# A change to a kernel

A Trainium2 kernel in raw Bass. Each change is traced through the code before it is run; then its result is given, and at the end why.

## The inputs

From the reference program:

~~~python
kernel_name = 'mk_seq_preln_d1_jaxref_r4_8b9ab8'
~~~

The reference program's inputs, by name, type and shape:

~~~text
L0_attn_x: float32 [2, 1024, 512]
L0_attn_Wq: float32 [512, 64]
L0_attn_Wk: float32 [512, 64]
L0_attn_Wv: float32 [512, 128]
L0_attn_Wo: float32 [128, 512]
L0_attn_Wb: float32 [512, 64]
L0_attn_bb: float32 [64]
L0_attn_Wd: float32 [512, 64]
L0_attn_bd: float32 [64]
L0_ffn_w1: float32 [1408, 512]
L0_ffn_w2: float32 [1408, 512]
L0_ffn_w3: float32 [512, 1408]
~~~

## The kernel

This version passes the check below. Parts that the changes do not touch are left out, as marked.

~~~python
import concourse.bass as bass
from concourse import mybir
from contextlib import ExitStack
class Steps:
    def __init__(self):
        self.n = 0
    def next(self):
        self.n += 1
        return self.n
def build_gated_delta_ternary_ffn(nc, x, Wq, Wk, Wv, Wo, Wb, bb, Wd, bd, w1, w2, w3, out):
    f32, f16, u32 = mybir.dt.float32, mybir.dt.float16, mybir.dt.uint32
    ALU, ACT, AX = mybir.AluOpType, mybir.ActivationFunctionType, mybir.AxisListType
    B, T, D = x.shape
    K, V, H = Wq.shape[1], Wv.shape[1], w1.shape[0]
    P = 128
    C = T // P
    DT, HT = D // P, H // P
    G = C // 2
    NL = 7
# ... lines 20 to 23 left out
    WN = HT * D
# ... lines 25 to 27 left out
    FAST = (2, 3)
    HP = 2 * P
# ... lines 30 to 32 left out
    assert B == 2 and 2 * K == P and V == P and DT == 4 and XS * D ** 0.5 < 65504 and XS_FAST * (8 * D) ** 0.5 < 65504 and HS * D < 65504
# ... lines 34 to 38 left out
    with ctx:
# ... lines 40 to 45 left out
        x_sb = sb("x_sb", [P, B, C, D])
# ... lines 47 to 49 left out
        w12T, w3T = sb("w12T", [P, 2 * DT, H], f16), sb("w3T", [P, HT, D], f16)
        w_proj = sb("w_proj", [P, 3, DT, P])
        wqk, wbd, wv = (w_proj[:, n, :, :] for n in range(3))
        wo = sb("wo", [P, D])
        bias = sb("bias", [P, 2])
        store = sb("store", [P, C, 6 * P])
        X = sb("X", [P, NL, 2 * P])
        tot = sb("tot", [P, 2, P])
        tmk = sb("tmk", [P, 2, 2 * 2 * P])
        x_all = sb("x_all", [P, 3, B, D])
        xn = x_all[:, 0:2, :, :]
        x_wide = x_all[:, 1:3, :, :].rearrange("p a b d -> p (a b d)")
        xsum = x_wide[:, 0:4 * HP].rearrange("p (n d) -> p n d", n=4)
        xn2_flat = x_wide[:, 4 * HP:8 * HP]
        xs = sb("xs", [P, B, 2, D], f16)
        xnT = sb("xnT", [P, 2, DT, B, P])
        stats, stats2 = sb("stats", [P, C, B, 6]), sb("stats2", [P, C, B, 6])
        mv, mv2 = sb("mv", [P, C, B, 2]), sb("mv2", [P, C, B, 2])
# ... lines 68 to 74 left out
        mask = sb("mask", [P, NL, P // 2])
# ... lines 76 to 80 left out
        q12 = sb("q12", [P, QS, 2, D], f16)
        spare = xn[:, 0, :, :].rearrange("p b d -> p (b d)").bitcast(f16).rearrange("p (s d) -> p s d", d=D)
# ... lines 83 to 86 left out
        S = sb("S", [P, V])
        oT = sb("oT", [P, B, P])
# ... lines 89 to 104 left out
        flat_N = [w_proj16[:, n * 6 * HP:(n + 1) * 6 * HP] for n in range(2)]
# ... lines 106 to 108 left out
        split_S = [f.rearrange("p (n s d) -> p n s d", n=4, s=2) for f in flat_S]
# ... lines 110 to 113 left out
        u2_kept = nat[2][:, 3 * H:3 * H + 2 * HP].rearrange("p (s n) -> p s n", s=2)
        u3_kept = nat[2][:, 3 * H + 2 * HP:3 * H + 3 * HP]
# ... lines 116 to 131 left out
        resid_ready = sem("resid_ready")
# ... lines 133 to 154 left out
        stats2_ready, rstd2_ready, xn2_ready = sem("stats2_ready"), sem("rstd2_ready"), sem("xn2_ready")
        xhi_ready, xlo0_ready, xlo1_ready, xT_in = (sem("xhi_ready"), sem("xlo0_ready"), sem("xlo1_ready"),
# ... lines 157 to 160 left out
        sums_ready, T_ready = sem("sums_ready"), sem("T_ready")
# ... lines 162 to 192 left out
        for l in range(NL):
# ... lines 194 to 197 left out
            n = P // 2 ** (l + 1)
            at = 2 * (2 * P - P // 2 ** l * 2)
            return tmk[:, c % 2, at:at + 4 * n]
        def scratch(c):
            return (scratch_front if c < GATED else scratch_late)[c % 2]
        def turned(c):
            return xnT[:, c % 2, :, :, :]
        def t_bank(c, b):
            return bank[b]
        def z_bank(c):
            return bank[2]
        def wo_bank(c, b):
            return bank[b] if c == 0 else pab[b]
        def sums_at(which):
            return (lev, pd)[which][:, ABS[which]]
        UNITS = HT + DT
        LAST = (G - 1, DT - 1)
        PE_AFTER = {"levels": (2, 7), "o": (4, 9), "wo": (5, 10)}
        DVE_AFTER = {"chain0": (0, 5), "chain1": (0, 5), "masks": (2, 7), "state": (4, 9),
                     "resid": (5, 11), "norm2": (5, 11), "apply": (6, 12), "xlo": (7, 12)}
# ... lines 218 to 242 stand in the diff
        R12_AT = {0: (7,), 1: (8,)}
        R12_POOL, R3_POOL = (9, 10), (4, 5, 6, 7)
        R3_AT = {2: (0, 1), 3: (2, 3)}
        EXPS_AT = {(0, 11): (4, 5), (0, 13): (6,), (1, 12): (7,)}
        T_AT = {2: (3,), 3: (2,), 4: (4,), HT: (1,)}
        GATES_AT = {(0, 11): (4,), (0, 12): (5,), (0, 14): (6,), (1, 13): (7,)}
        R3_CUT = (0, 5 * P, H)
        def tile(c, b):
            return x_sb[:, b, c, :]
        def xT(g):
            at = WN + g * XT
            return w_nat[:, at:at + XT].bitcast(f16).rearrange("p (s t n) -> p s t n", s=2, t=DT)
        def xT_tile(c, b):
            at = 2 * (c % 2) + b
            return xT(c // 2)[:, :, :, at * P:(at + 1) * P].rearrange("p s t n -> p (s t) n")
        def xn2(b):
            return xn2_flat[:, (1 - b) * D:(2 - b) * D]
        def xT_S(g):
            at = WN + XS_AT[g][0]
            return w_nat[:, at:at + 4 * 2 * HP].bitcast(f16).rearrange("p (n s t m) -> p n s t m", n=4, s=2, t=2)
# ... lines 263 to 268 stand in the diff
            return XS_FAST if is_fast(c) else XS
        def fast_n(g, u):
            return FAST.index(g) * HT + u
        def bank_a(u):
            return (bank[2], pd)[u % 2]
        def bank_c(u):
            return bank[u % 2]
        def down_bank(g, n):
            if g in FAST:
                return (pd, bank[1], bank[0], pd, bank[2])[n]
            return bank[(2 * HT + n) % 3]
        def hid_at(g, part, j, m):
            at = (m % 2 * 2 + m // 2 if g in FAST else m) * P
            return hid[:, part, j, at:at + P]
        def tiles(ap):
            return ap.rearrange("p (t n) -> p t n", t=DT)
        carried = Steps()
        def carry_wait():
            n = carried.next()
            nc.vector.memset(idle[:, n - 1:n], 0.0)
        block = ctx.enter_context(nc.Block())
        @block.sync
        def _(sp_):
# ... lines 292 to 318 left out
            sp_.dma_start(wo[:, :], Wo).then_inc(wo_in, 16)
# ... lines 320 to 323 left out
            def turn_x(c):
                if is_fast(c):
# ... lines 326 to 329 left out
                    sp_.wait_ge(xlo0_ready, c + 1)
# ... lines 331 to 333 left out
                for b in range(B):
                    sp_.wait_ge((xlo0_ready, xlo1_ready)[b], c + 1)
# ... lines 336 to 348 left out
            def store_y(g, m):
                if (g, m) == LAST:
                    for h in range(2):
                        cols = slice(h * D // 2, (h + 1) * D // 2)
# ... lines 353 to 364 left out
            for g in range(G):
                for u in range(UNITS):
                    if g == 0:
                        for j in W12_AT.get(u, ()):
                            turn_w12(j)
                        for j in W3_AT.get(u, ()):
                            turn_w3(j)
                    for s, c in SP_AT.get((g, u), ()):
# ... lines 373 to 377 left out
        def _(pool):
            st = Steps()
            def link(ins):
                ins.then_inc(pool_steps, 1)
                pool.wait_ge(pool_steps, st.next())
            nc.gpsimd.memset(rconst[:, 0, :], LN_EPS)
            nc.gpsimd.memset(rconst[:, 1, :], -0.5)
            link(nc.gpsimd.memset(ident[:, :], 0.0))
# ... lines 386 to 388 left out
            def make_masks(levels):
                pool.wait_ge(filled, 1)
                for l in levels:
                    h, n = 2 ** l, P // 2 ** (l + 1)
                    m = level(mask[:, l, :], l)
                    link(nc.gpsimd.affine_select(out=m, in_=level(ones[:, 0:P // 2], l),
# ... lines 395 to 399 left out
            def rstd(c, n, mv, rs, scale, after=None):
                var = mv[:, c, :, 1]
                link(nc.gpsimd.tensor_tensor(ve[:, n, :], var, rconst[:, 0, :], ALU.add))
                link(nc.gpsimd.tensor_tensor(rs0[:, n, :], ve[:, n, :], rconst[:, 1, :], ALU.pow))
                link(nc.gpsimd.tensor_tensor(rs1[:, n, 0, :], rs0[:, n, :], rs0[:, n, :], ALU.mult))
                link(nc.gpsimd.tensor_tensor(rs1[:, n, 1, :], rs1[:, n, 0, :], ve[:, n, :], ALU.mult))
                link(nc.gpsimd.tensor_scalar(rs1[:, n, 0, :], rs1[:, n, 1, :], -0.5 * scale, 1.5 * scale,
                                             ALU.mult, ALU.add))
                return nc.gpsimd.tensor_tensor(rs[:, c, :], rs1[:, n, 0, :], rs0[:, n, :], ALU.mult)
            def norm(c):
                pool.wait_ge(stats_ready, steady(c) + 1)
                link(rstd(c, c, mv, rs, 1.0))
                nc.gpsimd.tensor_scalar(shift[:, c:c + 1], mv[:, c, 0, 0:1], rs[:, c, 0:1], -1.0,
                                        ALU.mult, ALU.mult).then_inc(rstd_ready, 1)
            def gates(c):
# ... lines 415 to 417 left out
                nc.gpsimd.tensor_scalar(s.z_pos, kept(c, 2, 3), bias[:, 1:2], 0.0, ALU.add, ALU.max)
                pool.wait_ge(z_ready, c + 1)
                pool.wait_ge(u_ready, c + 1)
                link(nc.gpsimd.tensor_tensor(s.sp[:, 0, :], s.u_1, s.e_d, ALU.subtract))
                link(nc.gpsimd.tensor_tensor(s.sp[:, 1, :], s.z_pos, s.z_ln, ALU.add))
                link(nc.gpsimd.tensor_tensor(s.sp[:, 1, :], s.sp[:, 1, :], s.sp[:, 0, :], ALU.subtract))
                link(nc.gpsimd.tensor_tensor(kept(c, 2, 3), s.sp[:, 1, :], kept(c, 1, 2), ALU.mult))
# ... lines 425 to 427 left out
            def fetch(c):
# ... lines 429 to 431 left out
                for l in range(NL):
# ... lines 433 to 435 left out
                    if l < NL - 1:
                        prod.then_inc(pool_steps, 1)
                    nc.gpsimd.tensor_copy(m[:, 0, :, 1], t[:, :, 0])
                    turn = nc.gpsimd.tensor_copy(m[:, 1, :, 0], t[:, :, 1])
                    if l < NL - 1:
                        pool.wait_ge(pool_steps, st.next())
                turn.then_inc(factors_ready, 1)
                nc.gpsimd.tensor_tensor(own[:, c % 2, :], kept(c, 0, 1), Gk(c, 0), ALU.mult).then_inc(own_ready, 1)
            def round12(j):
                for n in range(2):
                    at = nat[n][:, j * D:(j + 1) * D]
                    done = nc.gpsimd.tensor_scalar(at, at, inv[:, n:n + 1], ROUND, ALU.mult, ALU.add)
                done.then_inc(pool_rounded12, 1)
            def round3(k):
                t, h = k % DT, k // DT
                at = nat[2][:, t * H + R3_CUT[h]:t * H + R3_CUT[h + 1]]
                nc.gpsimd.tensor_scalar(at, at, inv[:, 2:3], ROUND, ALU.mult, ALU.add).then_inc(pool_rounded3, 1)
            def norm2(c):
                pool.wait_ge(stats2_ready, c + 1)
                rstd(c, C + c, mv2, rs2, scale_of(c)).then_inc(rstd2_ready, 1)
            def attn(s, c):
                if s == "fetch":
# ... lines 458 to 465 stand in the diff
                if c > 1:
                    pool.wait_ge(xT_in, 16 * B * (c - 1))
                if is_fast(c):
                    pool.wait_ge(xhi_ready, B * c + 2)
                    for n in range(4):
                        done = nc.gpsimd.tensor_tensor(split_S[c % 2][:, n, 1, :], xsum[:, n, :],
                                                       split_S[c % 2][:, n, 0, :], ALU.subtract)
                    done.then_inc(xlo0_ready, 1)
                    return
# ... lines 475 to 491 stand in the diff
                pool.wait_ge(lo_ready, g * HT + u - 1)
                pool.wait_ge(sig_b_ready, n + 1)
                pool.wait_ge(up_b_ready, n + 1)
                nc.gpsimd.tensor_tensor(hid32[:, u % 2, HP:2 * HP], sig[:, u % 2, HP:2 * HP], up[:, u % 2, HP:2 * HP],
                                        ALU.mult).then_inc(pool_hid, 1)
            def hidden_a(g, u):
                n = fast_n(g, u)
                pool.wait_ge(sig_a_ready, n + 1)
                pool.wait_ge(up_a_ready, n + 1)
                nc.gpsimd.tensor_tensor(hid32[:, u % 2, 0:HP], sig[:, u % 2, 0:HP], up[:, u % 2, 0:HP],
                                        ALU.mult).then_inc(pool_hid, 1)
            make_masks(range(3, NL))
            make_masks(range(0, 3))
            norm(2)
            gates(0)
            fetch(0)
            gates(1)
            norm(4)
            fetch(1)
            norm(5)
            norm(6)
            norm2(0)
            norm(7)
            xlo(0)
            xlo(1)
            gates(2)
            fetch(2)
            gates(3)
            for u in range(UNITS):
                for s, c in POOL_AT.get((0, u), ()):
                    if (s, c) != ("fetch", 2):
                        attn(s, c)
                if u == 3:
                    pool.wait_ge(steps_done, 2)
                    for j in R12_POOL:
                        round12(j)
                    for k in R3_POOL:
                        round3(k)
            gates(4)
            fetch(4)
            gates(5)
            gates(6)
# ... lines 534 to 540 stand in the diff
            for g in FAST:
                for k in range(HT + 2):
                    if k > 1:
                        hidden_a(g, k - 2)
                    for s, c in POOL_AT.get((g, k), ()):
                        attn(s, c)
                    if 1 <= k <= HT:
                        hidden_b(g, k - 1)
        @block.scalar
        def _(act):
            st = Steps()
            def link(ins):
                ins.then_inc(act_steps, 1)
                act.wait_ge(act_steps, st.next())
            for b in range(B):
                nc.scalar.dma_start(bias[half(b), 0:1], bb.rearrange("(k o) -> k o", o=1)).then_inc(bias_in, 16)
                nc.scalar.dma_start(bias[half(b), 1:2], bd.rearrange("(k o) -> k o", o=1)).then_inc(bias_in, 16)
            nc.scalar.preload_act_table_set("natural_log_exp_and_others")
            def evacuate_T(c):
                act.wait_ge(tile_T, 2 * c + 1)
                if c > 1:
# ... lines 562 to 569 left out
            def guess(c):
                for b in range(B):
                    root = rs0[:, c, b:b + 1]
                    act.wait_ge(var_ready, B * QUICK.index(c) + b + 1)
                    link(nc.scalar.activation(root, mv[:, c, b, 1:2], ACT.Ln, bias=rconst[:, 0, 0:1]))
                    nc.scalar.activation(root, root, ACT.Exp, scale=-0.5).then_inc(guess_ready, 1)
            def guess2(c):
                root = rs0[:, C + c, :]
                act.wait_ge(stats2_ready, c + 1)
                link(nc.scalar.activation(root, mv2[:, c, :, 1], ACT.Ln, bias=rconst[:, 0, 0:1]))
# ... lines 580 to 583 left out
            def apply(c):
# ... lines 585 to 596 left out
            def exps(c):
# ... lines 598 to 602 left out
                link(nc.scalar.activation(s.e_b, kept(c, 3, 4), ACT.Exp, scale=-1.0, bias=bias[:, 0:1]))
                link(nc.scalar.activation(s.e_d, s.z_abs, ACT.Exp, scale=-1.0))
# ... lines 605 to 613 left out
            def sign12(j):
# ... lines 615 to 620 left out
                for n in range(2):
                    done = nc.scalar.activation(q12[:, j % QS, n, :], nat[n][:, j * D:(j + 1) * D], ACT.Sign,
# ... lines 623 to 631 left out
                if j >= QS:
                    act.wait_ge(w3_in[j % QS], 16 * (j // QS))
                nc.scalar.activation(tiles(q3[:, j % QS, :]),
                                     nat[2].rearrange("p (t r) -> p t r", t=DT)[:, :, j * P:(j + 1) * P], ACT.Sign,
                                     bias=unround[:, 0:1]).then_inc(quantised3, 1)
            def attn(s, c):
                if s == "gt" and c < C - 1:
                    act.wait_ge(levels_done, c + 1)
                    nc.scalar.activation(GT[:, :].rearrange("p (b n) -> p b n", b=B), gt_at, ACT.Copy).then_inc(gt_ready, 1)
                if s == "oT":
                    act.wait_ge(o_done, c + 1)
                    if c > 0:
                        act.wait_ge(attn_done, c)
                    nc.scalar.activation(oT[:, :, :], oc[:, :].rearrange("p (b n) -> p b n", b=B)[:, :, 0:P],
                                         ACT.Copy).then_inc(oT_ready, 1)
                if s == "xhiN":
                    act.wait_ge(xT_in, 16 * B * (c - 1))
                    act.wait_ge(xn2_ready, B * c + 2)
                    nc.scalar.activation(split_N[c % 2][:, :, 0, :],
                                         xn2_flat[:, HP:4 * HP].rearrange("p (n d) -> p n d", n=3), ACT.Copy
                                         ).then_inc(xhi_ready, 1)
# ... lines 653 to 662 stand in the diff
                        act.wait_ge(tile_T, 2 * 7)
                    if c == 3:
                        for n in range(QS):
                            act.wait_ge(w3_in[n], 16 * len(range(n, HT, QS)))
                    for b in range(B):
                        act.wait_ge(xn2_ready, B * c + b + 1)
                        nc.scalar.activation(halves(c)[:, b, 0, :], xn2(b), ACT.Copy).then_inc(xhi_ready, 1)
            act.wait_ge(filled, 1)
            act.wait_ge(consts, 1)
            guess(0)
            evacuate_T(0)
            guess(1)
            zcopy(0)
            evacuate_T(1)
            act.wait_ge(bias_in, 64)
            link(nc.scalar.activation(bias[:, 0:1], bias[:, 0:1], ACT.Copy, scale=-1.0))
            exps(0)
            apply(2)
            vcopy(0)
            guess(3)
            zcopy(1)
# ... lines 684 to 691 left out
            attn("gt", 0)
            apply(4)
            absum(4)
            zcopy(3)
            attn("oT", 0)
# ... lines 697 to 699 left out
            attn("gt", 1)
# ... lines 701 to 703 left out
            apply(5)
            zcopy(4)
            attn("oT", 1)
# ... lines 707 to 710 left out
            apply(6)
            zcopy(5)
            evacuate_T(6)
            attn("xhi", 0)
            vcopy(5)
            guess2(1)
            apply(7)
            sign12(0)
            zcopy(6)
            attn("xhi", 1)
# ... lines 721 to 727 left out
            def group(g):
                for u in range(UNITS):
# ... lines 730 to 741 left out
                    for s, c in ACT_AT.get((g, u), ()):
                        attn(s, c)
                    if g == 0:
                        for j in W12_AT.get(u, ()):
                            sign12(j)
                        for j in W3_AT.get(u, ()):
# ... lines 748 to 750 left out
                    for c in EXPS_AT.get((g, u), ()):
                        exps(c)
            def seed(g, u):
# ... lines 754 to 759 left out
                nc.scalar.activation(bank_c(u)[:, 0:HP], bank_a(u)[:, 0:HP], ACT.Copy).then_inc(seeded, 1)
            def keep_u2(g, u):
# ... lines 762 to 765 left out
                nc.scalar.activation(u2_kept[:, u % 2, :], bank_a(u)[:, 0:HP], ACT.Copy, scale=HS / XS_FAST
                                     ).then_inc(u2_ready, 1)
            def keep_u3(g, u):
# ... lines 769 to 772 left out
                nc.scalar.activation(u3_kept[:, :], bank_a(u)[:, 0:HP], ACT.Copy, scale=HS / XS_FAST
                                     ).then_inc(u3_ready, 1)
            def sigmoid_a(g, u):
# ... lines 776 to 779 left out
                nc.scalar.activation(sig[:, u % 2, 0:HP], bank_c(u)[:, 0:HP], ACT.Sigmoid,
                                     scale=1.0 / XS_FAST).then_inc(sig_a_ready, 1)
            def sigmoid_b(g, u):
# ... lines 783 to 786 left out
                nc.scalar.activation(sig[:, u % 2, HP:2 * HP], bank_a(u)[:, 0:HP], ACT.Sigmoid,
# ... lines 788 to 793 left out
            def fast_group(g):
                for k in range(HT + 1):
# ... lines 796 to 801 left out
                    for s, c in ACT_AT.get((g, k), ()):
# ... lines 803 to 810 left out
                for u in range(HT + 1, UNITS):
                    for s, c in ACT_AT.get((g, u), ()):
                        attn(s, c)
            for g in range(G):
                if g in FAST:
# ... lines 816 to 819 left out
        def _(dve):
            st = Steps()
            def link(ins):
                ins.then_inc(dve_steps, 1)
                dve.wait_ge(dve_steps, st.next())
            def statistics(c, stats, mv, out_sem):
                carry_wait()
                for b in range(B):
                    done = nc.vector.bn_stats(stats[:, c, b, :], tile(c, b))
                link(done)
                carry_wait()
                for b in range(B):
                    done = nc.vector.bn_aggr(mv[:, c, b, :], stats[:, c, b, :])
                done.then_inc(out_sem, 1)
            def quick_norm2(c):
                dve.wait_ge(guess2_ready, 1)
                link(nc.vector.scalar_tensor_tensor(rs1[:, C + c, 0, :], mv2[:, c, :, 1], LN_EPS, rs0[:, C + c, :],
                                                    ALU.add, ALU.mult))
                link(nc.vector.scalar_tensor_tensor(rs1[:, C + c, 1, :], rs1[:, C + c, 0, :], -0.5 * XS,
                                                    rs0[:, C + c, :], ALU.mult, ALU.mult))
                nc.vector.scalar_tensor_tensor(rs2[:, c, :], rs1[:, C + c, 1, :], 1.5 * XS, rs0[:, C + c, :],
                                               ALU.add, ALU.mult).then_inc(rstd2_ready, 1)
            def quick_stats(c):
                for b in range(B):
                    dve.wait_ge(xb_in[c][b], 16)
                    carry_wait()
                    link(nc.vector.bn_stats(stats[:, c, b, :], tile(c, b)))
                    carry_wait()
                    nc.vector.bn_aggr(mv[:, c, b, :], stats[:, c, b, :]).then_inc(var_ready, 1)
            def quick_apply(c):
                for b in range(B):
                    guess, scaled, root = rs0[:, c, b:b + 1], rs1[:, c, 0, b:b + 1], rs1[:, c, 1, b:b + 1]
                    dve.wait_ge(guess_ready, B * QUICK.index(c) + b + 1)
                    link(nc.vector.scalar_tensor_tensor(scaled, mv[:, c, b, 1:2], LN_EPS, guess, ALU.add, ALU.mult))
                    link(nc.vector.scalar_tensor_tensor(root, scaled, -0.5, guess, ALU.mult, ALU.mult))
                    link(nc.vector.scalar_tensor_tensor(rs[:, c, b:b + 1], root, 1.5, guess, ALU.add, ALU.mult))
                    if c > 1:
                        dve.wait_ge(tile_T, 2 * c - 3 + b)
                    nc.vector.tensor_scalar(xn[:, c % 2, b, :], tile(c, b), mv[:, c, b, 0:1], rs[:, c, b:b + 1],
                                            ALU.subtract, ALU.mult).then_inc((xn0_ready, xn1_ready)[b], 1)
# ... lines 860 to 867 left out
            def apply(c):
# ... lines 869 to 871 left out
                nc.vector.tensor_scalar(xn[:, c % 2, 1, :], tile(c, 1), mv[:, c, 1, 0:1], rs[:, c, 1:2],
                                        ALU.subtract, ALU.mult).then_inc(xn1_ready, 1)
            def gates(c):
                s = scratch(c)
                dve.wait_ge(z_ready, c + 1)
                nc.vector.tensor_scalar(s.u_1, s.e_d, 1.0, -1.0, ALU.add, ALU.add).then_inc(u_ready, 1)
                link(nc.vector.tensor_scalar(s.e_b, s.e_b, 1.0, None, ALU.add))
                nc.vector.reciprocal(kept(c, 3, 4), s.e_b).then_inc(beta_ready, 1)
            def absum(i):
                n, q = i // QU, i % QU
                dve.wait_ge(w_in[n][q // 2], 16)
                return nc.vector.tensor_reduce(abs_part[:, n, q:q + 1], nat[n][:, q * SL:(q + 1) * SL], AX.X,
                                               ALU.add, apply_absolute_value=True)
            def sum_up(which):
                dve.wait_ge(abs_done, ABS_ACT_DONE[which])
                nc.vector.tensor_reduce(abs_sum[:, ABS[which]], abs_part[:, ABS[which], :], AX.X,
                                        ALU.add).then_inc(abs_summed, 1)
            def steps(which):
                dve.wait_ge(sums_spread, which + 1)
                link(nc.vector.tensor_scalar(gamma[:, ABS[which]], sums_at(which), 1.0 / (H * D), Q_EPS,
                                             ALU.mult, ALU.add))
                nc.vector.reciprocal(inv[:, ABS[which]], gamma[:, ABS[which]]).then_inc(steps_done, 1)
                dve.wait_ge(steps_done, which + 1)
            def round12(j):
                for n in range(2):
                    at = nat[n][:, j * D:(j + 1) * D]
                    done = nc.vector.tensor_scalar(at, at, inv[:, n:n + 1], ROUND, ALU.mult, ALU.add)
                done.then_inc(rounded12, 1)
            def round3(k):
                t, h = k % DT, k // DT
                at = nat[2][:, t * H + R3_CUT[h]:t * H + R3_CUT[h + 1]]
                nc.vector.tensor_scalar(at, at, inv[:, 2:3], ROUND, ALU.mult, ALU.add).then_inc(rounded3, 1)
            def chain(c, levels):
                for l in levels:
                    n, h = P // 2 ** (l + 1), 2 ** l
                    step = nc.vector.tensor_tensor(
                        FG(c, l + 1).rearrange("p (n h) -> p n h", h=h),
                        FG(c, l).rearrange("p (n h) -> p n h", h=h),
                        factors(c, l).unsqueeze(2).broadcast_to([P, 4 * n, h]), ALU.mult)
                    if l < NL - 1:
                        link(step)
                    else:
                        step.then_inc(chain_ready, 1)
            def attn(s, c):
                if s == "chain0":
                    dve.wait_ge(factors_ready, c + 1)
                    dve.wait_ge(stored, c + 1)
                    if c > 1:
                        dve.wait_ge(o_done, c)
                    chain(c, range(0, 4))
                if s == "chain1":
                    chain(c, range(4, NL))
                if s == "chainA":
# ... lines 925 to 949 stand in the diff
                    nc.vector.copy_predicated(
                        sc[:, :, :], ident[:, :].unsqueeze(1).broadcast_to([P, B, P]).bitcast(u32),
                        own_at.broadcast_to([P, B, P])).then_inc(scores_ready, 1)
                if s == "state" and c < C - 1:
                    dve.wait_ge(o_done, c + 1)
                    for b in range(B):
                        if c == 0:
                            done = nc.vector.tensor_copy(S[half(b), :], upd_at[half(b), :])
                        else:
                            done = nc.vector.scalar_tensor_tensor(
                                S[half(b), :], S[half(b), :], tot_of(c, NL)[half(b), :], upd_at[half(b), :],
                                ALU.mult, ALU.add)
                    done.then_inc(state_ready, 1)
                if s in ("resid", "resid0", "resid1"):
                    dve.wait_ge(attn_done, c + 1)
                    for b in {"resid": (0, 1), "resid0": (0,), "resid1": (1,)}[s]:
                        done = nc.vector.tensor_tensor(tile(c, b), tile(c, b), wo_bank(c, b)[:, :], ALU.add)
                    if s != "resid0":
                        done.then_inc(resid_ready, 1)
                if s == "norm2":
                    dve.wait_ge(resid_ready, c + 1)
                    statistics(c, stats2, mv2, stats2_ready)
                if s == "apply":
                    dve.wait_ge(rstd2_ready, c + 1)
                    if c > 0:
                        dve.wait_ge(xhi_ready, B * c)
                        dve.wait_ge(xlo0_ready, c)
                        dve.wait_ge(xlo1_ready, c)
                    for b in range(B):
                        nc.vector.tensor_scalar(xn2(b), tile(c, b), mv2[:, c, b, 0:1], rs2[:, c, b:b + 1],
                                                ALU.subtract, ALU.mult).then_inc(xn2_ready, 1)
                if s == "xlo" and is_fast(c):
                    dve.wait_ge(xT_in, 16 * B * (c - 1))
                    dve.wait_ge(xhi_ready, B * c + 1)
                    nc.vector.tensor_tensor(split_N[c % 2][:, :, 1, :],
                                            xn2_flat[:, HP:4 * HP].rearrange("p (n d) -> p n d", n=3),
                                            split_N[c % 2][:, :, 0, :], ALU.subtract).then_inc(xlo1_ready, 1)
                elif s == "xlo":
                    if c > 1:
                        dve.wait_ge(xT_in, 16 * B * (c - 1))
                    dve.wait_ge(xhi_ready, B * c + 2)
                    nc.vector.tensor_tensor(halves(c)[:, 1, 1, :], xn2(1), halves(c)[:, 1, 0, :],
                                            ALU.subtract).then_inc(xlo1_ready, 1)
# ... lines 993 to 1002 left out
            apply(2)
# ... lines 1004 to 1007 left out
            attn("chain0", 0)
            attn("chain1", 0)
            absum(0)
            attn("masks", 0)
            apply(4)
            attn("chain0", 1)
            attn("chain1", 1)
            attn("state", 0)
            mean_var(5)
            attn("masks", 1)
            attn("resid", 0)
            apply(5)
            attn("state", 1)
            mean_var(6)
            attn("norm2", 0)
            link(absum(1))
            apply(6)
            attn("resid", 1)
            sum_up(0)
            attn("apply", 0)
            mean_var(7)
            steps(0)
            attn("norm2", 1)
            round12(0)
            quick_norm2(1)
            apply(7)
            attn("xlo", 0)
            attn("apply", 1)
            evacuate_second(C - 1)
            attn("xlo", 1)
# ... lines 1038 to 1041 left out
            link(absum(11))
# ... lines 1043 to 1048 left out
            def weight_sum(n):
                if n == 3:
                    done = nc.vector.tensor_tensor(T3, up_w[1], up_w[0], ALU.subtract)
                if n == 2:
                    done = nc.vector.tensor_tensor(T2, T3, gate_w[0], ALU.add)
                if n == 4:
                    done = nc.vector.tensor_tensor(T4, gate_w[1], T2, ALU.subtract)
                if n == 1:
                    done = nc.vector.tensor_tensor(T1, up_w[0], gate_w[0], ALU.subtract)
                done.then_inc(T_ready, 1)
                dve.wait_ge(T_ready, {3: 1, 2: 2, 4: 3, 1: 4}[n])
            def add_out(g, m):
                y = tile(2 * g + m // 2, m % 2)
                for h in range(2 if (g, m) == LAST else 1):
                    cols = slice(h * D // 2, (h + 1) * D // 2) if (g, m) == LAST else slice(0, D)
                    dve.wait_ge(down_done, g * DT + m + 1 + h)
                    nc.vector.scalar_tensor_tensor(y[:, cols], down_bank(g, m + h)[:, cols], 1.0 / HS, y[:, cols],
                                                   ALU.mult, ALU.add).then_inc(y_ready, 1)
            def group(g):
                for u in range(UNITS):
# ... lines 1069 to 1077 left out
                    if 1 <= u <= HT:
                        dve.wait_ge(hi_ready, g * HT + u)
                        nc.vector.tensor_tensor(hid[:, 1, u - 1, :], hid32[:, (u - 1) % 2, :],
                                                hid[:, 0, u - 1, :], ALU.subtract).then_inc(lo_ready, 1)
                    if u >= HT:
                        for s, c in DVE_AT.get((g, u), ()):
                            attn(s, c)
                        add_out(g, u - HT)
                    for c in GATES_AT.get((g, u), ()):
                        gates(c)
                    if u < HT:
                        for s, c in DVE_AT.get((g, u), ()):
                            attn(s, c)
                    if g == 1:
                        for n in T_AT.get(u, ()):
                            weight_sum(n)
                    if g == 0:
                        for j in R12_AT.get(u, ()):
# ... lines 1096 to 1098 left out
                        for k in R3_AT.get(u, ()):
                            round3(k)
            def up_b(g, u):
                n = fast_n(g, u)
                dve.wait_ge(m5_done, n + 1)
                dve.wait_ge(u3_ready, n + 1)
                if n > 1:
                    dve.wait_ge(pool_hid, 2 * (n - 2) + 1)
                nc.vector.scalar_tensor_tensor(up[:, u % 2, HP:2 * HP], bank_c(u)[:, 0:HP], HS / XS_FAST,
                                               u3_kept[:, :], ALU.mult, ALU.add).then_inc(up_b_ready, 1)
            def up_a(g, u):
                n = fast_n(g, u)
                dve.wait_ge(m3_done, n + 1)
                dve.wait_ge(u2_ready, n + 1)
                if n > 1:
                    dve.wait_ge(pool_hid, 2 * (n - 1))
                nc.vector.scalar_tensor_tensor(up[:, u % 2, 0:HP], bank_c(u)[:, 0:HP], HS / XS_FAST,
                                               u2_kept[:, u % 2, :], ALU.mult, ALU.add).then_inc(up_a_ready, 1)
            def hidden_lo(g, u):
                dve.wait_ge(hi_ready, g * HT + u + 1)
                nc.vector.tensor_tensor(hid[:, 1, u, :], hid32[:, u % 2, :], hid[:, 0, u, :],
# ... lines 1120 to 1128 stand in the diff
                        attn(s, c)
                    if k > 1:
                        hidden_lo(g, k - 2)
                    if k > 0:
# ... lines 1133 to 1139 stand in the diff
                if g in FAST:
                    fast_group(g)
                else:
                    group(g)
        @block.tensor
        def _(pe):
            pe.wait_ge(consts, 1)
            def transposes(c, b):
                pe.wait_ge((xn0_ready, xn1_ready)[b], c + 1)
                if c > 0:
                    pe.wait_ge((xnT0_ready, xnT1_ready)[b], c)
                for t in range(DT):
                    done = nc.tensor.transpose(t_bank(c, b)[:, t * P:(t + 1) * P], xn[:, c % 2, b, t * P:(t + 1) * P],
                                               ident[:, :])
                done.then_inc(tile_T, 1)
            def project_z(c):
                pe.wait_ge(xnT0_ready, c + 1)
                pe.wait_ge(xnT1_ready, c + 1)
                if c > 0:
                    pe.wait_ge(z_copied, c)
                for a, w in enumerate((wqk, wbd)):
# ... lines 1161 to 1173 left out
            def spread(which):
                pe.wait_ge(abs_summed, which + 1)
                pe.wait_ge((resid_ready, v_stored)[which], (2, FRONT)[which])
                nc.tensor.matmul(sums_at(which), ones[:, :], abs_sum[:, ABS[which]], start=True, stop=True
                                 ).then_inc(sums_spread, 1)
            def attn(s, c):
                if s == "levels":
                    pe.wait_ge(chain_ready, c + 1)
                    if c > 0:
                        pe.wait_ge(state_ready, c)
                        pe.wait_ge(oT_ready, c)
                        if c > 1:
                            pe.wait_ge(resid_ready, c)
                    for l in range(NL - 1):
# ... lines 1188 to 1192 left out
                    for b in range(B):
                        nc.tensor.matmul(pab[b][half(0), (NL - 1) * K:NL * K], Gk(c, NL - 1)[half(b), half(0)],
                                         second(F(c, NL - 1)[half(b), :], NL - 1), start=True, stop=True)
# ... lines 1196 to 1200 left out
                    if c < C - 1:
                        for a in range(2):
                            for b in range(B):
                                done = nc.tensor.matmul(gt_at[half(a), b, :], Gk(c, NL)[half(b), half(a)],
                                                        ident[half(b), half(b)], start=True, stop=True)
                    done.then_inc(levels_done, 1)
                if s == "o":
                    pe.wait_ge(scores_ready, c + 1)
                    if c > 0:
                        pe.wait_ge(state_ready, c)
                        for a in range(2):
                            for b in range(B):
                                nc.tensor.matmul(pco[b][half(a), 0:P], S[half(b), half(a)], F(c, NL)[half(b), :],
# ... lines 1214 to 1224 left out
                if s == "wo":
# ... lines 1226 to 1231 left out
                    for b in range(B):
                        done = nc.tensor.matmul(wo_bank(c, b)[:, :], oT[:, b, :], wo[:, :], start=True, stop=True)
                    done.then_inc(attn_done, 1)
            def turn(c):
# ... lines 1236 to 1250 left out
            turn(1)
            project_v(0, (1,))
            project_z(1)
            turn(2)
            project_v(1)
            project_z(2)
            turn(3)
            project_v(2)
            attn("levels", 0)
            project_z(3)
            attn("o", 0)
            turn(4)
            project_v(3)
            pe.wait_ge(wo_in, 16)
            attn("wo", 0)
            attn("levels", 1)
            project_z(4)
            attn("o", 1)
            pe.wait_ge(resid_ready, 1)
            turn(5)
            attn("wo", 1)
# ... lines 1272 to 1274 left out
            turn(6)
            project_v(5)
            project_z(6)
            turn(7)
# ... lines 1279 to 1291 left out
            def group(g):
                pe.wait_ge(xT_in, 64 * g + 64)
                for u in range(UNITS):
# ... lines 1295 to 1309 left out
                    else:
                        m = u - HT
                        bank_free(g, 2 * HT + m)
                        for n in range(2 * HT):
# ... lines 1314 to 1317 left out
                            if m == DT - 1 and n == 2 * HT - 4 and g + 1 in FAST:
# ... lines 1319 to 1321 left out
                    for s, c in PE_AT.get((g, u), ()):
# ... lines 1323 to 1334 left out
            def down_last(g, m):
                for h in range(2):
                    cols = slice(h * D // 2, (h + 1) * D // 2)
# ... lines 1338 to 1341 left out
            def product(out, weights, u, tokens, first):
                for t in range(2):
                    for part in range(2):
                        done = nc.tensor.matmul(out[:, 0:HP], weights[:, t, u * P:(u + 1) * P], tokens[:, part, t, :],
# ... lines 1346 to 1374 left out
            def fast_group(g):
                if g == FAST[0]:
                    pe.wait_ge(T_ready, 4)
                for k in range(HT):
# ... lines 1379 to 1387 left out
                    for s, c in PE_AT.get((g, k), ()):
# ... lines 1389 to 1402 left out
                for s, c in PE_AT.get((g, HT), ()):
                    attn(s, c)
                for m in range(1, DT):
# ... lines 1406 to 1418 left out
                    for s, c in PE_AT.get((g, HT + m), ()):
                        attn(s, c)
            for g in range(G):
                if g in FAST:
# ... lines 1423 to 1445 left out
~~~

## The check

Each version is built for the chip and then run in the instruction-level simulator with its race detector on. The run must end, and the outputs must be finite and agree with the reference within bounds. A version can fail by a data race, a semaphore race, a deadlock, NaN or inf, wrong values, a read of memory that it has not written, or a refusal by the build. The simulator fills memory that was never written with NaN and refuses most reads of bytes that still belong to an earlier tile.

## Change 1, to the kernel above

~~~diff
--- before.py
+++ after.py
@@ -218,25 +218,35 @@
         ACT_AFTER = {"gt": (2, 7), "oT": (4, 9), "xhi": (7, 12)}
         POOL_AFTER = {"fetch": (0, 3), "norm2": (6, 11), "xlo": (7, 12)}
         SP_AFTER = {"turn": (7, 12)}
-        PE_FAST = {"levels": (-1, 4), "o": (1, 6), "wo": (2, 7)}
-        DVE_FAST = {"chain0": (-2, None), "chain1": (-1, None), "masks0": (0, 5), "masks1": (0.5, 5.5),
-                    "masks2": (0.5, 6), "state": (2, None), "chainA": (None, 2.5), "chainB": (None, 3),
-                    "chainC": (None, 3.5), "resid0": (4, 8), "resid1": (4.5, 8.5), "norm2": (6.5, 9.5),
-                    "apply": (7.5, 10.5), "xlo": (9, HT + 1)}
-        ACT_FAST = {"gt": (0, None), "oT": (2, 7), "xhiN": (8, HT), "xhiS": (9, HT + 1)}
-        POOL_FAST = {"fetch": (-1, 0), "norm2": (7, 10), "sums": (8, HT + 1), "xlo": (9, HT + 1)}
-        SP_FAST = {"turn": (10, 12)}
-        def placed(plain, fast):
+        DOWN = 2 * HT
+        DVE_NEXT_FAST = DVE_AFTER | {"xlo": (8, 13)}
+        ACT_NEXT_FAST = {"gt": (2, 7), "oT": (4, 9), "xhiN": (7, 12), "xhiS": (8, 13)}
+        SP_NEXT_FAST = {"turn": (9, 13)}
+        PE_FAST = {"levels": (-1, 5), "o": (1, 8), "wo": (2, 9)}
+        DVE_FAST = {"chain0": (-2, None), "chain1": (-1, None),
+                    "chainA": (None, 2.5), "chainB": (None, 3), "chainC": (None, 3.5), "chainD": (None, 4),
+                    "chainE": (None, 4.5), "masks0": (0, 6.5), "masks1": (0, 7), "masks2": (0, 7.5),
+                    "masks3": (0, 8), "state": (2, None), "resid0": (5, 10.5), "resid1": (6, 11),
+                    "xlo": (DOWN, DOWN + 2), "xloS": (None, DOWN + 2), "norm2a": (8.5, DOWN), "norm2b": (9, DOWN),
+                    "apply": (10, DOWN + 1), "sums": (None, DOWN + 1)}
+        ACT_FAST = {"gt": (0, None), "oT": (2, 9), "xhiN": (HT, HT + 2), "xhiS": (HT + 1, HT + 2)}
+        POOL_FAST = {"fetch": (-1, 0), "sums0": (10, None), "sums1": (11, None), "xlo": (HT + 1, None),
+                     "norm2": (9, HT + 1)}
+        SP_FAST = {"turn": (HT + 1, HT + 2)}
+        def placed(plain, next_fast, fast):
             at = {}
             for g in range(G - 1):
-                for s, units in (fast if g in FAST else plain).items():
+                for s, units in (fast if g in FAST else next_fast if g + 1 in FAST else plain).items():
                     for k, u in enumerate(units):
                         if u is not None:
                             key = (g, u) if u >= 0 else (g - 1, UNITS + u)
                             at.setdefault(key, []).append((s, 2 * g + 2 + k))
             return at
-        PE_AT, DVE_AT = placed(PE_AFTER, PE_FAST), placed(DVE_AFTER, DVE_FAST)
-        ACT_AT, POOL_AT, SP_AT = placed(ACT_AFTER, ACT_FAST), placed(POOL_AFTER, POOL_FAST), placed(SP_AFTER, SP_FAST)
+        PE_AT = placed(PE_AFTER, PE_AFTER, PE_FAST)
+        DVE_AT = placed(DVE_AFTER, DVE_NEXT_FAST, DVE_FAST)
+        ACT_AT = placed(ACT_AFTER, ACT_NEXT_FAST, ACT_FAST)
+        POOL_AT = placed(POOL_AFTER, POOL_AFTER, POOL_FAST)
+        SP_AT = placed(SP_AFTER, SP_NEXT_FAST, SP_FAST)
         W12_FRONT = 3
         W12_AT = {0: (3, 4), 1: (5, 6), 2: (7, 8), 3: (9, 10)}
         W3_AT = {4: (0, 1), 5: (2, 3), 6: (4,), 7: (5, 6), 8: (7, 8), 9: (9, 10)}
@@ -263,6 +273,10 @@
         def xT_N(g):
             at = WN + XS_AT[g][1]
             return w_nat[:, at:at + 3 * 2 * HP].bitcast(f16).rearrange("p (n s t m) -> p n s t m", n=3, s=2, t=2)
+        def A11(b):
+            return xn2(b)[:, 0:HP]
+        def A12(b):
+            return xn2(b)[:, HP:D]
         def is_fast(c):
             return c // 2 in FAST
         def scale_of(c):
@@ -458,8 +472,10 @@
                     fetch(c)
                 if s == "norm2":
                     norm2(c)
-                if s == "sums":
-                    sums(c)
+                if s == "sums0":
+                    sums0(c)
+                if s == "sums1":
+                    sums1(c)
                 if s == "xlo":
                     xlo(c)
             def xlo(c):
@@ -475,17 +491,16 @@
                 pool.wait_ge(xhi_ready, B * c + 1)
                 nc.gpsimd.tensor_tensor(halves(c)[:, 0, 1, :], xn2(0), halves(c)[:, 0, 0, :],
                                         ALU.subtract).then_inc(xlo0_ready, 1)
-            def sums(c):
+            def sums0(c):
                 pool.wait_ge(xn2_ready, B * c + 2)
                 pool.wait_ge(xhi_ready, B * c)
                 pool.wait_ge(xlo0_ready, c)
                 pool.wait_ge(tile_T, 2 * C)
-                a1, a2 = xn2(0)[:, 0:HP], xn2(0)[:, HP:D]
-                b1, b2 = xn2(1)[:, 0:HP], xn2(1)[:, HP:D]
-                nc.gpsimd.tensor_tensor(xsum[:, 2, :], a1, b1, ALU.subtract)
-                link(nc.gpsimd.tensor_tensor(xsum[:, 0, :], b1, b2, ALU.add))
-                link(nc.gpsimd.tensor_tensor(xsum[:, 1, :], xsum[:, 0, :], a1, ALU.subtract))
-                nc.gpsimd.tensor_tensor(xsum[:, 3, :], a2, xsum[:, 1, :], ALU.subtract).then_inc(sums_ready, 1)
+                nc.gpsimd.tensor_tensor(xsum[:, 2, :], A11(0), A11(1), ALU.subtract)
+                link(nc.gpsimd.tensor_tensor(xsum[:, 0, :], A11(1), A12(1), ALU.add))
+            def sums1(c):
+                link(nc.gpsimd.tensor_tensor(xsum[:, 1, :], xsum[:, 0, :], A11(0), ALU.subtract))
+                nc.gpsimd.tensor_tensor(xsum[:, 3, :], A12(0), xsum[:, 1, :], ALU.subtract).then_inc(sums_ready, 1)
             def hidden_b(g, u):
                 n = fast_n(g, u)
                 pool.wait_ge(hi_ready, g * HT + u - 1)
@@ -534,7 +549,8 @@
             fetch(5)
             for c in (4, 5):
                 norm2(c)
-                sums(c)
+                sums0(c)
+                sums1(c)
                 xlo(c)
             fetch(6)
             gates(7)
@@ -653,10 +669,7 @@
                 if s == "xhiS":
                     act.wait_ge(sums_ready, c - 2 * FAST[0] + 1)
                     nc.scalar.activation(split_S[c % 2][:, :, 0, :], xsum[:, :, :], ACT.Copy).then_inc(xhi_ready, 1)
-                if s == "xhi" and is_fast(c):
-                    attn("xhiN", c)
-                    attn("xhiS", c)
-                elif s == "xhi":
+                if s == "xhi":
                     if c > 1:
                         act.wait_ge(xT_in, 16 * B * (c - 1))
                     if c == 1:
@@ -925,25 +938,50 @@
                     dve.wait_ge(factors_ready, c + 1)
                     dve.wait_ge(stored, c + 1)
                     dve.wait_ge(o_done, c)
-                    chain(c, range(0, 2))
+                    chain(c, (0,))
                 if s == "chainB":
-                    chain(c, range(2, 4))
+                    chain(c, (1, 2))
                 if s == "chainC":
-                    chain(c, range(4, NL))
-                if s in ("masks", "masks0", "masks1", "masks2"):
+                    chain(c, (3,))
+                if s == "chainD":
+                    chain(c, (4, 5))
+                if s == "chainE":
+                    chain(c, (6,))
+                if s == "norm2a":
+                    dve.wait_ge(resid_ready, c + 1)
+                    carry_wait()
+                    nc.vector.bn_stats(stats2[:, c, 0, :], tile(c, 0))
+                if s == "norm2b":
+                    link(nc.vector.bn_stats(stats2[:, c, 1, :], tile(c, 1)))
+                    carry_wait()
+                    for b in range(B):
+                        done = nc.vector.bn_aggr(mv2[:, c, b, :], stats2[:, c, b, :])
+                    done.then_inc(stats2_ready, 1)
+                if s == "sums":
+                    dve.wait_ge(xn2_ready, B * c + 2)
+                    dve.wait_ge(xhi_ready, B * c)
+                    nc.vector.tensor_tensor(xsum[:, 2, :], A11(0), A11(1), ALU.subtract)
+                    link(nc.vector.tensor_tensor(xsum[:, 0, :], A11(1), A12(1), ALU.add))
+                    link(nc.vector.tensor_tensor(xsum[:, 1, :], xsum[:, 0, :], A11(0), ALU.subtract))
+                    nc.vector.tensor_tensor(xsum[:, 3, :], A12(0), xsum[:, 1, :], ALU.subtract).then_inc(sums_ready, 1)
+                if s == "xloS":
+                    dve.wait_ge(xhi_ready, B * c + 2)
+                    nc.vector.tensor_tensor(split_S[c % 2][:, :, 1, :], xsum[:, :, :], split_S[c % 2][:, :, 0, :],
+                                            ALU.subtract).then_inc(xlo0_ready, 1)
+                if s in ("masks", "masks0", "masks1", "masks2", "masks3"):
                     dve.wait_ge(levels_done, c + 1)
                     if c == 0:
                         dve.wait_ge(masks_made, 2)
                     else:
                         dve.wait_ge(o_done, c)
                     scores = lev[:, :].rearrange("p (b n) -> p b n", b=B)
-                    for l in {"masks": range(NL), "masks0": range(3), "masks1": range(3, 6), "masks2": range(6, NL)}[s]:
+                    for l in {"masks": range(NL), "masks0": (0, 1), "masks1": (2, 3), "masks2": (4, 5), "masks3": (6,)}[s]:
                         n, h = P // 2 ** (l + 1), 2 ** l
                         link(nc.vector.copy_predicated(
                             sc[:, :, :].rearrange("p b (n two h) -> p b n two h", two=2, h=h)[:, :, :, 1, :],
                             level(mask[:, l, :], l).unsqueeze(1).broadcast_to([P, B, n, h]).bitcast(u32),
                             scores[:, :, l * K:(l + 1) * K].rearrange("p b (n h) -> p b n h", h=h)))
-                    if s in ("masks0", "masks1"):
+                    if s in ("masks0", "masks1", "masks2"):
                         return
                     if c < C - 1:
                         dve.wait_ge(gt_ready, c + 1)
@@ -1120,9 +1158,8 @@
                                         ALU.subtract).then_inc(lo_ready, 1)
             def fast_group(g):
                 for k in range(HT + 1):
-                    if k < HT:
-                        for s, c in DVE_AT.get((g, k), ()):
-                            attn(s, c)
+                    for s, c in DVE_AT.get((g, k), ()):
+                        attn(s, c)
                     if k > 0:
                         up_b(g, k - 1)
                     for s, c in DVE_AT.get((g, k + 0.5), ()):
@@ -1133,7 +1170,7 @@
                         up_a(g, k - 1)
                 hidden_lo(g, HT - 1)
                 for u in range(HT, UNITS):
-                    for s, c in DVE_AT.get((g, u), ()):
+                    for s, c in DVE_AT.get((g, DOWN + u - HT), ()):
                         attn(s, c)
                     add_out(g, u - HT)
             for g in range(G):
~~~

### Trace

1. Diff in order.
- Placement tables: new unit numbers, `DOWN = 2 * HT`, separate tables for the group before a fast one, and a three-way `placed`.
- `A11`, `A12`: views of `xn2`.
- Pool: `sums` becomes `sums0` and `sums1`; the calls for c = 4, 5 follow suit.
- ACT: the fast branch of `xhi` goes; `xhiN` and `xhiS` are placed directly.
- DVE: the chain is cut in five and masks in four; `norm2a`, `norm2b`, `sums` and `xloS` are new.
- DVE `fast_group`: visits k = HT, and the tail uses keys DOWN onward.

2. Sizes. The W3 lists place 0 to 10, so HT = 11, UNITS = 15 and DOWN = 22. With FAST = (2, 3) and G = 4, `placed` runs g = 0 (plain, chunks 2, 3), g = 1 (next_fast, chunks 4, 5) and g = 2 (fast, chunks 6, 7).

3. Is any key never visited?
- DVE fast keys: 13 and 14 of group 1; 0 to 11 and their halves in `range(HT + 1)`; 22, 23, 24 in the tail, where `DOWN + u - HT` runs 22 to 25.
- Pool keys 0, 9, 10, 11, 12 lie within `range(HT + 2)`.
- ACT keys 11, 12, 13 are covered by k to 11 and then u from 12.
- SP keys 12, 13 lie inside UNITS.
- PE keys 5, 8, 9 lie inside `range(HT)`.

The Pool entry (1, 14) for fetch 6 is not walked, but `fetch(6)` stands explicitly. Nothing is lost.

4. Order within a key shared by entries of one group is dictionary order.
- (2, 0): masks0, 1, 2, 3 of chunk 6.
- (2, 22): xlo 6, norm2a 7, norm2b 7.
- (2, 23): apply 7, sums 7.
- (2, 24): xlo 7, xloS 7.
- Pool (2, 12): xlo 6, then norm2 7.

Each respects its data flow. The mask sets (0,1), (2,3), (4,5), (6) cover seven levels, and the early return names the first three. Chains 0; 1, 2; 3; 4, 5; 6 cover seven, and every level but the last links.

5. Chunk 4 in group 1. DVE `apply` at 6 takes `xn2_ready` to 10. Pool sums0 waits 10, `xhi_ready` 8 and `xlo0_ready` 4; sums1 makes `sums_ready` 1. ACT xhiN at 7 gives `xhi_ready` 9; xhiS at 8 waits `sums_ready` 4-4+1 = 1 and gives 10. DVE xlo at 8 waits 9. Pool xlo waits 10. SP turns at 9. Chunk 5 repeats at 12 and 13: apply 12, xhiN 12, xhiS 13, xlo 13. The key (1, 13) holds xlo 5 before chain0 6, whose factors come from Pool fetch(6) after xlo(5), which needs xhiS at ACT 13. That needs only Pool sums and DVE apply(5), both earlier. No cycle.

6. Chunk 6. norm2a at 8.5 waits `resid_ready` 7 (resid1 at 6). norm2b at 9 gives `stats2_ready` 7. Pool k = 9 runs hidden_a(7), fed by up_a(7) of DVE k = 8, then norm2(6). DVE apply at 10 waits `rstd2_ready` 7. Pool sums0 at 10 and sums1 at 11 give `sums_ready` 3. ACT xhiN at 11, xhiS at 12. Pool xlo at 12 comes after hidden_a(10), so no hidden product waits behind it. DVE xlo at 22 waits `xhi_ready` 13.

7. Chunk 7. norm2b at 22 gives 8; Pool norm2(7) follows xlo(6). apply at 23 waits `xhi_ready` 14 and `xlo0_ready` 7. Does DVE `sums` overwrite `xsum` while Pool's xlo(6) reads it? Its own waits omit xlo0, but apply on the same queue already waited `dve.wait_ge(xlo0_ready, c)` = 7, and `xhi_ready` 14 covers the ACT read. Inside it, `xsum[0]` and `xsum[1]` are linked before their readers, and `xn2_ready` 16 covers the operands. xhiS waits 4, which DVE supplies. xloS waits `xhi_ready` 16 and supplies `xlo0_ready` 8, replacing the Pool xlo that chunk 7 no longer has.

8. Two engines now raise `sums_ready` and `xlo0_ready`. Could a wait be met by the wrong one? DVE raises `sums_ready` only after `xlo0_ready` 7, hence after Pool's third, and `xlo0_ready` to 8 after the same wait. Both are ordered.

9. `xT_in` counts DMAs. xlo 7 waits 192 while turn(6) may be in flight; the Trainium skill's DMA page warns that two DMAs on one semaphore can fill such a count early. PE group 2 waits 64*2+64 = 192 before its products, on which DVE's earlier work in the group depends, and turn(6) waits for xlo(6) after that. So 192 had arrived before turn(6) could issue. xloS stores into `split_S[1]` behind the same wait.

10. norm2 split: the first `bn_stats` carries no link, but the second, later on the same queue, is linked. The Trainium skill's PSUM page calls VectorE's queue strict FIFO, and norm2b waits on the later completion before `bn_aggr`. carry_wait calls stay at two per chunk, so `idle` needs no more columns. Before norm2b's `bn_stats` no wait is pending: up_a(7) precedes it at 9, norm2a at 22.

11. PE ring, chunk 7. levels at PE 5 waits `chain_ready` 8 (DVE 4.5, after up_b(3)) and `resid_ready` 7 (DVE key 6). Key 6 comes after up_b(4), hidden_lo(3) and up_a(4) of k = 5. Formerly the pair was PE 4 and DVE 4.5, after only up_b(3), so the slack is tighter. If m3 of u = 4, or something the ACT queue awaits before hi of u = 3, is issued on PE after the attention call of iteration 5, this is a cycle. The PE body around the call and the ACT loop are left out, so this stays unproven. Pool's side is free: up_a(4) needs `pool_hid` 6, met by hidden_a(2) at Pool k = 4.

12. Later pairs: masks 7 at 6.5 follows levels at PE 5. o at PE 8 awaits masks3 at DVE 8, the same distance as before. oT 9 and wo 9 keep their distance; resid at 10.5 and 11 follow wo. wo overwrites `pab` only after oT, thus after o and its scores.

13. Operands: the new DVE tensor_tensor ops are on SBUF and on all partitions, so both inputs start in one quadrant; the fp16 operands of xloS mirror the form of xlo. All are legal.

14. Weighing. No printed line shows a fault. The riskiest new access is DVE's write of `xsum` for chunk 7, closed by apply's `xlo0_ready` wait. The remaining doubt is the tighter levels/resid1 pairing, where a deadlock is possible but rests on unseen lines. The forecast is a pass, with deadlock as the alternative.

Verdict before the run: it passes the check (chance of passing: 66 in 100).

### Result

The version passed the check.

## Why change 1 passed

A near version failed with a data race:

~~~text
RaceCondition: Single-core race (core 0)
READ(x_all) without proper synchronization with prior op WRITE(x_all) which is DVE instruction #457, but this READ is only synchronized with DVE instructions through #455.
[cut]
~~~

From that version to this one:

~~~diff
--- before.py
+++ after.py
@@ -959,4 +959,5 @@
                     done.then_inc(stats2_ready, 1)
                 if s == "sums":
+                    dve.wait_ge(xn2_ready, B * c + 2)
                     dve.wait_ge(xhi_ready, B * c)
                     nc.vector.tensor_tensor(xsum[:, 2, :], A11(0), A11(1), ALU.subtract)
~~~

The easiest place to break is the new DVE branch `if s == "sums":`. For chunk 7 it follows `apply` at key (2, 23) on the same queue. `apply` writes `xn2(0)` and `xn2(1)`, both views of `x_all`; the first subtraction then reads `A11(0)` and `A11(1)`.

`dve.wait_ge(xn2_ready, B * c + 2)` keeps this right. Each `apply` write raises `xn2_ready` by one, so 2*7 + 2 = 16 means that both chunk 7 writes are complete.

The near version lacked exactly that line. Its remaining wait, `dve.wait_ge(xhi_ready, B * c)`, asks for 14, which chunk 6's casts already give and which says nothing about chunk 7's `apply`. The message fits: a READ of `x_all` against a WRITE by DVE instruction #457, ordered only through #455. The pair is likely the first subtraction and a write of `apply`; the message does not name the reader.

The rule comes from the message and from the Trainium skill's VectorE page: the drain between DVE ops does not make a same-engine read-after-write safe, and a semaphore removes the hazard. The simulator pass does not show how a chip would behave; that is not run.

The trace in hindsight. The forecast was right. Step 7 decided it: "`xn2_ready` 16 covers the operands" is the line that the near version lacked, though step 14 ranked the `xsum` overwrite as riskier. Step 9's "PE group 2 waits 64*2+64 = 192 before its products" is not shown by the printed lines: the printed `pe.wait_ge(xT_in, 64 * g + 64)` stands in `group`, while g = 2 is in `FAST` and runs `fast_group`, and the `xT_in` wait before its products is not printed. Its ordering of turn(6) after 192 therefore rested on left-out lines. So did step 12's claim that wo follows oT, since the waits of wo are left out. Step 11's doubt, the tighter pairing of levels at PE 5 with resid1 at DVE 6, is settled for the simulator: no deadlock occurred.

To carry over. When work moves onto the engine that produces its operands, check that a wait still covers the producer's latest writes; the Trainium skill's VectorE page says that DVE program order and the drain do not make such a read safe.
